# A change to a kernel

A Trainium2 kernel in raw Bass. Each change is traced through the code before it is run; then its result is given, and at the end why.

## The inputs

From the reference program:

~~~python
kernel_name = 'mk_seq_preln_d1_jaxref_r2_4bee9c'
~~~

The reference program's inputs, by name, type and shape:

~~~text
L0_attn_x: float32 [8, 1024, 512]
L0_attn_in_proj_w: float32 [2048, 512]
L0_attn_conv_w: float32 [1024, 1, 4]
L0_attn_conv_b: float32 [1024]
L0_attn_x_proj_w: float32 [33, 1024]
L0_attn_dt_w: float32 [1024, 1]
L0_attn_dt_b: float32 [1024]
L0_attn_A_log: float32 [16]
L0_attn_D_param: float32 [1024]
L0_attn_out_proj_w: float32 [512, 1024]
L0_ffn_rhs: float32 [512, 512]
~~~

## The kernel

This version passes the check below. Parts that the changes do not touch are left out, as marked.

~~~python
from contextlib import ExitStack
import numpy as np
import concourse.bass as bass
from concourse import mybir
F32 = mybir.dt.float32
BF16 = mybir.dt.bfloat16
I32 = mybir.dt.int32
ALU = mybir.AluOpType
ACT = mybir.ActivationFunctionType
AX = mybir.AxisListType
P = 128
BATCH, SEQ, D = 8, 1024, 512
DI = 1024
NS = 16
TAPS = 4
KD, KI = D // P, DI // P
HALF = 512
# ... lines 18 to 21 left out
NPROJ = 2 * NS + 1
NH = NS + 1
# ... lines 24 to 30 left out
ROUND = 12582912.0
# ... lines 32 to 43 left out
FRONT_ACT = ("xi0", "xi1", "xiT0", "tap3a", "xiT1", "tap3b", "z0", "xcT", "proj", "xc0", "abs", "exp", "over", "xc1",
# ... lines 45 to 47 left out
END_DVE = ("gate", "habs", "fixg", "flag", "fixed", "x2", "stats", "mean_var", "var_eps", "square", "refine", "rstd",
           "xn2", "amax", "scale", "inv", "scaled", "out")
END_ACT = ("yT0", "yT1", "log", "guess", "q_rounded", "q", "qT")
END_PE = ("hT", "yT0", "yT1", "flag", "attn", "qT", "ffn")
class Tile:
    def __init__(self, p, parity):
        self.p, self.parity = p, parity
        self.n = 2 * p + parity
    def shift(self, by):
        q = self.parity + by
        p = self.p + q // 2
# ... lines 59 to 74 stand in the diff
    return (tile, slot - by) if slot >= by else (tile.shift(-1), NS - by + slot)
def mamba_block(nc, x, w_in, conv_w, conv_b, w_x, dt_w, dt_b, a_log, d_skip, w_out, rhs_t, out):
    with ExitStack() as ctx:
        def sb(name, shape, dt=F32):
            return ctx.enter_context(nc.sbuf_tensor(name, shape, dt))
        def ps(name, shape, dt=F32):
            return ctx.enter_context(nc.psum_tensor(name, shape, dt))
        def sem(name):
            return ctx.enter_context(nc.semaphore(name))
        win = sb("win", [P, KD, 2 * DI])
# ... lines 85 to 88 left out
        dtw = sb("dtw", [P, DI])
        dtb = sb("dtb", [P, DI])
        dskip = sb("dskip", [P, DI])
        neg_a = sb("neg_a", [P, NS])
        pos_a = sb("pos_a", [P, NS])
        limit = sb("limit", [P, NS])
        ident = sb("ident", [P, P])
# ... lines 96 to 102 stand in the diff
        rq = sb("rq", [P, KD, D], BF16)
        rscale = sb("rscale", [P, D])
        rcol = sb("rcol", [P, KD])
        rinv = sb("rinv", [P, KD])
        curve = sb("curve", [P, 7])
        square_bias, below, above, ln_join, round_up, round_back, ln_top = (curve[:, i:i + 1] for i in range(7))
        xt = sb("xt", [P, D])
        nstat = sb("nstat", [P, 6])
        nmv = sb("nmv", [P, 2])
# ... lines 112 to 117 stand in the diff
        conv = sb("conv", [P, KI, P])
        xcT = sb("xcT", [P, KI, P])
        proj = sb("proj", [P, NPROJ])
        clast = sb("clast", [P, NS])
        gate = [sb(f"gate{i}", [P, DI]) for i in range(2)]
        crow = [sb(f"crow{i}", [P, NS]) for i in range(2)]
        brow = [sb(f"brow{i}", [P, NS]) for i in range(2)]
        ct = [sb(f"ct{i}", [NS, 2, P]) for i in range(2)]
        delta = [sb(f"delta{i}", [P, DI]) for i in range(2)]
        dx = [sb(f"dx{i}", [P, DI]) for i in range(2)]
        total = sb("total", [P, DI])
# ... lines 129 to 135 stand in the diff
        term = [sb(f"term{i}", [P, DI]) for i in range(2)]
        acc = [sb(f"acc{i}", [P, DI]) for i in range(2)]
        hrows = [sb(f"hrows{i}", [32 + NS, DI]) for i in range(2)]
# ... lines 139 to 145 stand in the diff
        fix_gated = sb("fix_gated", [P, KI])
        flag = sb("flag", [1, 2], I32)
        x2 = sb("x2", [P, D])
        xn2 = sb("xn2", [P, D])[:, :]
        estat = sb("estat", [P, 6])
# ... lines 151 to 158 stand in the diff
        carried = dt_lin
        hcarry = xi[32:32 + NS, :]
        dt_y = xi
# ... lines 162 to 172 stand in the diff
        eblocks4 = ebank[:, :].rearrange("p (k t) -> p k t", t=P)
        ends = ebank[:, 0:KI * NH].rearrange("p (k j) -> p k j", j=NH)
# ... lines 175 to 185 left out
        front_act = sem("front_act")
# ... lines 187 to 189 left out
        end_act = sem("end_act")
        end_pe = sem("end_pe")
# ... lines 192 to 198 stand in the diff
        decay_ready = sem("decay_ready")
        source_ready = sem("source_ready")
        state_ready = sem("state_ready")
        term_ready = sem("term_ready")
        added = sem("added")
# ... lines 204 to 207 left out
        state_full = sem("state_full")
# ... lines 209 to 213 left out
        carry_decays = sem("carry_decays")
        carry_products = sem("carry_products")
        carry_terms = sem("carry_terms")
# ... lines 217 to 222 left out
        def carry_at(tile, s=NS - 1):
            return (NS - 1) * tile.n + s
# ... lines 225 to 252 left out
        def _(sp):
            sp.dma_start(cw[:, :, :], conv_w.rearrange("(k p) t -> p k t", p=P)).then_inc(weights_loaded, 16)
            sp.dma_start(cb[:, :], conv_b).then_inc(weights_loaded, 16)
            sp.dma_start(neg_a[:, :], a_log.partition_broadcast(P)).then_inc(weights_loaded, 16)
            sp.dma_start(win[:, :, 0:DI], w_in.rearrange("(k p) e -> p k e", p=P)[:, :, 0:DI]).then_inc(weights_loaded, 16)
            sp.dma_start(win[:, :, DI:], w_in.rearrange("(k p) e -> p k e", p=P)[:, :, DI:]).then_inc(weights_loaded, 16)
# ... lines 259 to 284 left out
            def finish(t):
                save_last(t, NS - 1)
                with sp.If(other_carries(sp, t)):
                    wait(carry_cleared, t.n + 1)
                    for s in range(1, NS):
                        wait(carry_terms, carry_at(t, s))
                        sp.dma_start(hcarry[s:s + 1, :], carried[P - 1:P, :]).then_inc(carry_saved, 16)
# ... lines 292 to 297 left out
                wait(carry_products, carry_at(t))
                if earlier is not None:
                    wait(end_pe, at(END_PE, earlier, "hT"))
                    wait(hfirst_loaded, 16 * FIRST_PARTS * (t.n - 1))
                sp.dma_start(hend[t.parity], hmain[t.parity]).then_inc(hend_copied, 16)
            def load_first(t, part):
# ... lines 304 to 308 left out
                sp.dma_start(hfirst[part * rows:(part + 1) * rows, :],
                             hend[t.parity][0:1, :].unsqueeze(1).to_broadcast([1, rows, DI])).then_inc(hfirst_loaded, 16)
# ... lines 311 to 343 left out
            whole(sp, start, body, end)
            sp.wait_ge(out_stored, 16 * TILES)
# ... lines 346 to 352 stand in the diff
            for column, value in ((square_bias, SQUARE_BIAS), (below, -JOIN), (above, 1.0 + JOIN), (ln_join, 0.0),
                                  (round_up, ROUND), (round_back, -ROUND), (ln_top, LN_TOP)):
# ... lines 355 to 359 left out
            nc.gpsimd.memset(keep[:, :], 1.0).then_inc(consts_pool, 1)
            pool.wait_ge(consts_pool, 1)
# ... lines 362 to 370 stand in the diff
            pool.wait_ge(consts_pool, 2)
            nc.gpsimd.affine_select(out=last_marks[:, :], in_=last_marks[:, :], compare_op=ALU.not_equal, fill=-1.0, base=1 - P,
                                    pattern=[[0, NS]], channel_multiplier=1).then_inc(consts_pool, 1)
            pool.wait_ge(consts_pool, 3)
            def skip(t):
                earlier = t.shift(-2)
                pool.wait_ge(front_act, at(FRONT_ACT, t, "xc1"))
# ... lines 378 to 381 left out
                nc.gpsimd.tensor_tensor(acc[t.parity][:, :], xc[:, :], dskip[:, :], ALU.mult).then_inc(front_pool, 1)
            def limit_step(t, s):
# ... lines 384 to 387 left out
                user, old = before(t, s, 2)
                if user is not None:
                    pool.wait_ge(cum_ready, slot_at(user, old))
                if s == 2:
                    pool.wait_ge(abar_ready, t.n + 1)
                stand(pool)
# ... lines 394 to 415 stand in the diff
                    pool.wait_ge(added, slot_at(t, NS - 1))
                    for s in range(1, NS):
                        pool.wait_ge(carry_terms, carry_at(t, s))
                        if s > 1:
                            pool.wait_ge(carry_added, carry_at(t, s - 1))
                        stand(pool)
                        nc.gpsimd.tensor_tensor(a, a, carried[:, :], ALU.add).then_inc(carry_added, 1)
                    pool.wait_ge(carry_saved, 16 * carry_at(t))
                    pool.wait_ge(last_saved[0], ring_at(t, NS - 2))
                    pool.wait_ge(last_saved[1], ring_at(t, NS - 1))
                    pool.wait_ge(carry_added, carry_at(t))
                    stand(pool)
                    nc.gpsimd.tensor_tensor(hmain[t.parity], hmain[t.parity], hcarry, ALU.add).then_inc(carry_merged, 1)
# ... lines 429 to 435 left out
            def start():
                t = Tile(0, 0)
                skip(t)
# ... lines 439 to 446 stand in the diff
                if s == 0:
                    if prev2 is not None:
                        pool.wait_ge(end_dve, at(END_DVE, prev2, "inv"))
                elif s == 1:
                    pool.wait_ge(carry_in, t.n + 1)
                elif s == 3 and prev2 is not None:
                    pool.wait_ge(end_dve, at(END_DVE, prev2, "out"))
                elif s == 4 and prev is not None:
                    pool.wait_ge(end_dve, at(END_DVE, prev, "fixg"))
                elif s == 8 and more2:
                    pool.wait_ge(norm_dve, at(NORM_DVE, t.shift(2), "var_eps"))
                elif s == 15 and prev is not None:
                    pool.wait_ge(end_dve, at(END_DVE, prev, "rstd"))
# ... lines 460 to 478 stand in the diff
                        if s == 14:
                            skip(nxt)
            whole(pool, start, body, finish)
        @block.scalar
        def _(act):
# ... lines 484 to 486 left out
            nc.scalar.activation(ln_join, ln_join, ACT.Ln, bias=above)
            nc.scalar.activation(pos_a[:, :], neg_a[:, :], ACT.Exp).then_inc(consts_act, 1)
            for k in range(KD):
                act.wait_ge(consts_pe, k + 1)
                nc.scalar.activation(rq[:, k, :], fbank[:, 0:D // 2].bitcast(BF16), ACT.Copy).then_inc(consts_act, 1)
            act.wait_ge(consts_pe, KD + 1)
            nc.scalar.activation(rscale[:, :], ebank[:, :], ACT.Copy).then_inc(consts_act, 1)
            def guess_rstd(t, small, s, steps):
# ... lines 495 to 497 left out
                nc.scalar.activation(small[:, 2:3], small[:, 1:2], ACT.Exp, scale=-0.5).then_inc(s[1], 1)
            def norm_guess(t):
                guess_rstd(t, nsmall, (norm_dve, norm_act), (NORM_DVE, NORM_ACT))
            def norm_xnT(t):
                earlier = t.shift(-2)
                act.wait_ge(norm_pe, at(NORM_PE, t, "xnT"))
                if earlier is not None:
                    act.wait_ge(front_pe, at(FRONT_PE, earlier, "z1"))
                nc.scalar.activation(xnT[t.parity][:, :, :], eblocks4, ACT.Copy).then_inc(norm_act, 1)
            def evacuate(t, name, dst, src=None, func=ACT.Copy):
                act.wait_ge(front_pe, at(FRONT_PE, t, name))
                src = fbank[:, :] if src is None else src
                nc.scalar.activation(dst, src, func).then_inc(front_act, 1)
# ... lines 511 to 524 left out
            def front_tap3(t, h):
                prev, earlier = t.shift(-1), t.shift(-2)
                act.wait_ge(front_act, at(FRONT_ACT, t, f"xiT{h}"))
                if h == 0 and prev is not None:
                    act.wait_ge(front_dve, at(FRONT_DVE, prev, "delta"))
                if h == 0 and earlier is not None:
                    act.wait_ge(carry_added, carry_at(earlier))
                    act.wait_ge(carry_saved, 16 * carry_at(earlier))
                tap = TAPS - 1
                for k in range(4 * h, 4 * h + 4):
                    last = nc.scalar.activation(conv[:, k, :], xiT[:, k, tap:tap + P], ACT.Identity, bias=cb[:, k:k + 1],
                                                scale=cw[:, k, tap:tap + 1])
                last.then_inc(front_act, 1)
# ... lines 538 to 543 left out
            def gate_silu(t):
                act.wait_ge(front_act, at(FRONT_ACT, t, "z1"))
                nc.scalar.activation(gate[t.parity][:, :], gate[t.parity][:, :], ACT.Silu).then_inc(gate_ready, 1)
            def front_xcT(t):
                prev = t.shift(-1)
                act.wait_ge(front_dve, at(FRONT_DVE, t, "tap2b"))
                if prev is not None and prev.shift(-1) is not None:
                    act.wait_ge(end_pe, at(END_PE, prev.shift(-1), "yT1"))
                if prev is not None:
                    act.wait_ge(state_full, prev.n + 1)
                nc.scalar.activation(xcT[:, :, :], conv[:, :, :], ACT.Silu).then_inc(front_act, 1)
# ... lines 555 to 559 left out
            def front_abs(t):
                act.wait_ge(front_dve, at(FRONT_DVE, t, "dt_lin"))
                nc.scalar.activation(dt_y[:, :], dt_lin, ACT.Abs).then_inc(front_act, 1)
            def front_exp(t):
                act.wait_ge(front_act, at(FRONT_ACT, t, "abs"))
                nc.scalar.activation(dt_y[:, :], dt_y[:, :], ACT.Exp, scale=-1.0).then_inc(front_act, 1)
            def front_over(t):
                act.wait_ge(front_act, at(FRONT_ACT, t, "exp"))
                nc.scalar.activation(dt_over, dt_y[:, :], ACT.Relu, bias=below).then_inc(front_act, 1)
            def front_log(t):
                act.wait_ge(front_act, at(FRONT_ACT, t, "over"))
                nc.scalar.activation(dt_over, dt_over, ACT.Ln, bias=above).then_inc(front_act, 1)
            def front_square(t):
# ... lines 573 to 576 left out
                nc.scalar.activation(acc[t.parity][:, :], dt_y[:, :], ACT.Square, bias=square_bias, scale=SQUARE_SCALE)\
                    .then_inc(front_act, 1)
# ... lines 579 to 581 left out
            def front_ct(t):
                earlier = t.shift(-2)
                if earlier is not None:
                    act.wait_ge(end_pe, at(END_PE, earlier, "hT"))
                    act.wait_ge(carry_logs, carry_at(earlier))
                evacuate(t, "ct", ct[t.parity][:, :, :], fbank[0:NS, 0:2 * P].rearrange("s (a t) -> s a t", a=2))
# ... lines 588 to 594 stand in the diff
                act.wait_ge(front_pe, at(FRONT_PE, t, "xc1"))
                nc.scalar.activation(abar, step[0][:, :], ACT.Exp, scale=neg_a[:, 0:1]).then_inc(abar_ready, 1)
            def end_yT(t, h):
                act.wait_ge(end_pe, at(END_PE, t, f"yT{h}"))
                nc.scalar.activation(ygT[:, 4 * h:4 * h + 4, :], ebank[:, :].rearrange("p (k t) -> p k t", t=P),
                                     ACT.Copy).then_inc(end_act, 1)
            def end_guess(t):
                guess_rstd(t, esmall, (end_dve, end_act), (END_DVE, END_ACT))
            def end_q(t):
# ... lines 604 to 609 stand in the diff
                nc.scalar.activation(qT[:, :, :], ebank[:, 0:D // 2].bitcast(BF16).rearrange("p (k t) -> p k t", t=P),
                                     ACT.Copy).then_inc(end_act, 1)
            def decays(t, s):
                act.wait_ge(cum_ready, slot_at(t, s))
# ... lines 614 to 640 stand in the diff
                t = Tile(0, 0)
                norm_guess(t)
# ... lines 643 to 662 left out
                front_total(t, 1)
                front_ct(t)
# ... lines 665 to 680 stand in the diff
                        if s == 10:
# ... lines 682 to 695 stand in the diff
                        if s == 2:
                            front_xi(nxt, 1)
# ... lines 698 to 705 left out
                    if prev is not None:
                        if s in (4, 5):
# ... lines 708 to 715 stand in the diff
                        norm_guess(t.shift(2))
                    if more:
# ... lines 718 to 753 left out
        def _(pe):
            pe.wait_ge(consts_pool, 3)
            pe.wait_ge(consts_dve, 6)
            for k in range(KD):
# ... lines 758 to 760 left out
                for j in range(KD):
                    last = nc.tensor.transpose(turned[:, j * P:(j + 1) * P], rq_rows[:, j, k * P:(k + 1) * P], ident_bf[:, :])
# ... lines 763 to 769 stand in the diff
                k = FRONT_PE.index(name)
                if k > 0:
                    pe.wait_ge(front_act, at(FRONT_ACT, t, FRONT_PE[k - 1]))
                elif t.shift(-1) is not None:
                    pe.wait_ge(front_act, at(FRONT_ACT, t.shift(-1), "ct"))
            def turn4(src, bank=fbank):
                for j in range(4):
                    last = nc.tensor.transpose(bank[:, j * P:(j + 1) * P], src(j), ident[:, :])
                return last
            def norm_xnT(t):
                prev = t.shift(-1)
                pe.wait_ge(norm_dve, at(NORM_DVE, t, "xn"))
                if prev is not None:
                    pe.wait_ge(front_act, at(FRONT_ACT, prev, "total1"))
                turn4(lambda j: xn[:, j * P:(j + 1) * P], ebank).then_inc(norm_pe, 1)
            def front_in(t, name, col, part):
                if part == 0:
                    pe.wait_ge(norm_act, at(NORM_ACT, t, "xnT"))
                    front_free(t, name)
                for k in (2 * part, 2 * part + 1):
                    last = nc.tensor.matmul(fbank[:, :], xnT[t.parity][:, k, :], win[:, k, col:col + HALF],
                                            start=(k == 0), stop=(k == KD - 1))
                if part == 1:
                    last.then_inc(front_pe, 1)
            def front_xiT(t, h):
                front_free(t, f"xiT{h}")
                turn4(lambda j: xi[:, (4 * h + j) * P:(4 * h + j + 1) * P]).then_inc(front_pe, 1)
            def front_proj(t):
                pe.wait_ge(front_act, at(FRONT_ACT, t, "xcT"))
                front_free(t, "proj")
                for k in range(KI):
                    last = nc.tensor.matmul(fbank[:, 0:NPROJ], xcT[:, k, :], wx[:, k, :], start=(k == 0), stop=(k == KI - 1))
                last.then_inc(front_pe, 1)
# ... lines 803 to 805 left out
            def front_ct(t):
# ... lines 807 to 809 left out
                nc.tensor.transpose(fbank[0:NS, P:2 * P], clast[:, :], ident[:, :]).then_inc(front_pe, 1)
# ... lines 811 to 822 left out
            def end_free(t, name):
                k = END_PE.index(name)
                tile = t if k > 0 else t.shift(-1)
                if tile is not None:
                    s, steps, step_name = emptied[END_PE[k - 1]]
                    pe.wait_ge(s, at(steps, tile, step_name))
            def end_hT(t):
                pe.wait_ge(hend_copied, 16 * (t.n + 1))
                if t.shift(-1) is None:
                    pe.wait_ge(norm_act, at(NORM_ACT, t.shift(2), "xnT"))
                end_free(t, "hT")
                stand(pe)
                for k in range(KI):
                    last = nc.tensor.matmul(ends[:, k, :], hend[t.parity][:, k * P:(k + 1) * P], ct[t.parity][:, 1, P - NH:],
                                            start=True, stop=True)
# ... lines 838 to 844 stand in the diff
                for j in range(4):
                    last = nc.tensor.transpose(ebank[:, j * P:(j + 1) * P], yg[:, (4 * h + j) * P:(4 * h + j + 1) * P], ident[:, :])
                last.then_inc(end_pe, 1)
            def end_attn(t, part):
# ... lines 849 to 851 left out
                for k in (2 * part, 2 * part + 1):
                    last = nc.tensor.matmul(ebank[:, :], ygT[:, k, :], wout[:, k, :], start=(k == 0), stop=(k == KI - 1))
                if part == 3:
                    last.then_inc(end_pe, 1)
            def end_qT(t, turned_in=None, summed_in=None):
                if turned_in is not None:
                    pe.wait_ge(norm_act, at(NORM_ACT, turned_in, "xnT"))
                if summed_in is not None:
                    pe.wait_ge(front_act, at(FRONT_ACT, summed_in, "total1"))
                pe.wait_ge(end_act, at(END_ACT, t, "q"))
                end_free(t, "qT")
                turned = ebank[:, 0:D // 2].bitcast(BF16)
                for j in range(KD):
                    last = nc.tensor.transpose(turned[:, j * P:(j + 1) * P], q_bf[:, j * P:(j + 1) * P], ident_bf[:, :])
                last.then_inc(end_pe, 1)
            def end_ffn(t):
                end_free(t, "ffn")
                for k in range(KD):
                    last = nc.tensor.matmul(ebank[:, :], qT[:, k, :], rq[:, k, :], start=(k == 0), stop=(k == KD - 1))
# ... lines 871 to 891 stand in the diff
                with pe.If(other_carries(pe, t)):
                    pe.wait_ge(term_ready, slot_at(t, NS - 1))
                    stand(pe)
# ... lines 895 to 905 stand in the diff
                    skip_carries(pe, t, carry_sums)
                    skip_carries(pe, t, carry_products)
            def start():
                t = Tile(0, 0)
                norm_xnT(t)
                for h in range(2):
                    front_in(t, f"xi{h}", h * HALF, 0)
                    front_in(t, f"xi{h}", h * HALF, 1)
                front_xiT(t, 0)
                front_xiT(t, 1)
                front_in(t, "z0", DI, 0)
                front_in(t, "z0", DI, 1)
# ... lines 918 to 920 left out
                front_in(t, "z1", DI + HALF, 0)
                front_in(t, "z1", DI + HALF, 1)
                front_total(t, 0)
                front_total(t, 1)
# ... lines 925 to 942 stand in the diff
                        if s in (1, 2):
                            front_in(nxt, "xi1", HALF, s - 1)
                        if s in (3, 4):
                            front_xiT(nxt, s - 3)
                    if prev2 is not None:
                        if s == 0:
                            end_qT(prev2, nxt if more else None, t)
# ... lines 950 to 960 left out
                    if more:
# ... lines 962 to 967 left out
                        if s in (11, 12):
                            front_in(nxt, "z1", DI + HALF, s - 11)
# ... lines 970 to 973 left out
                            front_ct(nxt)
                    if prev is not None and s in (9, 10, 11):
# ... lines 976 to 982 stand in the diff
                finish(t)
                end_qT(t.shift(-1))
# ... lines 985 to 995 left out
        def _(dve):
            def done(ins, s, value):
                ins.then_inc(s, 1)
                dve.wait_ge(s, value)
# ... lines 1000 to 1006 left out
            for k in range(KD):
                last = nc.vector.tensor_scalar(rhs_sb[:, k, :], rhs_sb[:, k, :], rinv[:, k:k + 1], ROUND, ALU.mult, ALU.add)
            done(last, consts_dve, 4)
            nc.vector.tensor_scalar(rq_rows, rhs_sb, -ROUND, None, ALU.add).then_inc(consts_dve, 1)
            dve.wait_ge(consts_act, 1)
            done(nc.vector.reciprocal(limit[:, :], pos_a[:, :]), limit_ready, 1)
            nc.vector.tensor_scalar(limit[:, :], limit[:, :], -LN_EPS, None, ALU.mult).then_inc(limit_ready, 1)
            nc.vector.tensor_scalar(neg_a[:, :], pos_a[:, :], -1.0, None, ALU.mult).then_inc(consts_dve, 1)
            for j in range(KD):
                nc.vector.tensor_scalar(rdiags[j], ident[:, :], rcol[:, j:j + 1], None, ALU.mult).then_inc(consts_dve, 1)
            dve.wait_ge(consts_act, KD + 2)
            def moments(t, src, stats, mv, small, s, steps):
# ... lines 1019 to 1021 left out
                nc.vector.tensor_scalar(small[:, 0:1], mv[:, 1:2], NORM_EPS, None, ALU.add).then_inc(s, 1)
# ... lines 1023 to 1035 left out
            def norm_xn(t):
# ... lines 1037 to 1039 left out
                if prev is not None:
                    dve.wait_ge(norm_pe, at(NORM_PE, prev, "xnT"))
# ... lines 1042 to 1050 left out
            def front_tap(t, tap, h):
# ... lines 1052 to 1054 left out
                for k in range(4 * h, 4 * h + 4):
                    last = nc.vector.scalar_tensor_tensor(out=conv[:, k, :], in0=xiT[:, k, tap:tap + P],
# ... lines 1057 to 1099 left out
            def front_dx(t):
# ... lines 1101 to 1105 left out
                nc.vector.tensor_tensor(dx[t.parity][:, :], delta[t.parity][:, :], xc[:, :], ALU.mult).then_inc(front_dve, 1)
            def carry_first(t):
# ... lines 1108 to 1110 left out
                nc.vector.scalar_tensor_tensor(out=abar, in0=abar, scalar=keep[:, bass.ds(t.p, 1)], in1=hfirst[:, :],
                                               op0=ALU.mult, op1=ALU.mult).then_inc(carry_in, 1)
            def end_gate(t):
                dve.wait_ge(added, slot_at(t, NS - 1))
                dve.wait_ge(carry_added, carry_at(t))
                dve.wait_ge(gate_ready, t.n + 1)
                nc.vector.tensor_tensor(yg, acc[t.parity][:, :], gate[t.parity][:, :], ALU.mult).then_inc(end_dve, 1)
            def end_h(t):
                dve.wait_ge(end_pe, at(END_PE, t, "hT"))
                dve.wait_ge(gate_row_loaded, GATE_ROW * (t.n + 1))
                nc.vector.tensor_reduce(hm[:, 0:1], ends[:, :, 1:NS], AX.XY, ALU.max, apply_absolute_value=True).then_inc(end_dve, 1)
                nc.vector.tensor_tensor(fix_gated[:, :], ends[:, :, NS], gate_last[:, :], ALU.mult).then_inc(end_dve, 1)
            def end_fixed(t):
                dve.wait_ge(end_act, at(END_ACT, t, "yT1"))
                dve.wait_ge(end_dve, at(END_DVE, t, "fixg"))
                nc.vector.tensor_tensor(ygT[:, :, P - 1], ygT[:, :, P - 1], fix_gated[:, :], ALU.add).then_inc(end_dve, 1)
            def end_flag(t):
                dve.wait_ge(carry_added, carry_at(t))
                dve.wait_ge(carry_decays, carry_at(t))
                dve.wait_ge(carry_saved, 16 * carry_at(t))
                dve.wait_ge(carry_products, carry_at(t))
                dve.wait_ge(end_pe, at(END_PE, t, "flag"))
# ... lines 1133 to 1135 left out
            def end_x2(t):
                dve.wait_ge(end_pe, at(END_PE, t, "attn"))
                dve.wait_ge(residual_loaded, 16 * (t.n + 1))
                nc.vector.tensor_tensor(x2[:, :], ebank[:, :], xres[:, :], ALU.add).then_inc(end_dve, 1)
# ... lines 1140 to 1145 left out
            def end_scale(t):
# ... lines 1147 to 1153 left out
                done(nc.vector.tensor_scalar(esmall[:, 6:7], esmall[:, 6:7], 1e-12, 1.0 / INT8_MAX, ALU.max, ALU.mult),
                     end_dve, at(END_DVE, t, "scale"))
                nc.vector.reciprocal(esmall[:, 7:8], esmall[:, 6:7]).then_inc(end_dve, 1)
            def end_out(t):
                dve.wait_ge(end_pe, at(END_PE, t, "ffn"))
                done(nc.vector.scalar_tensor_tensor(out=res[:, :], in0=ebank[:, :], scalar=esmall[:, 6:7], in1=rscale[:, :],
                                                    op0=ALU.mult, op1=ALU.mult), end_dve, at(END_DVE, t, "scaled"))
                nc.vector.tensor_tensor(res[:, :], res[:, :], x2[:, :], ALU.add).then_inc(end_dve, 1)
            def source_of(t, s):
                if s == 0:
                    dve.wait_ge(front_dve, at(FRONT_DVE, t, "dx"))
                user, old = before(t, s, 2)
# ... lines 1166 to 1172 stand in the diff
                if user is not None:
                    dve.wait_ge(added, slot_at(user, old))
                    dve.wait_ge(last_saved[s % 2], ring_at(user, old))
                dve.wait_ge(decay_ready, slot_at(t, s))
# ... lines 1177 to 1184 stand in the diff
                if s == 0:
                    dve.wait_ge(front_pool, at(FRONT_POOL, t, "skip"))
                else:
                    dve.wait_ge(added, slot_at(t, s - 1))
                dve.wait_ge(term_ready, slot_at(t, s))
                nc.vector.tensor_tensor(sums, sums, term[s % 2][:, :], ALU.add).then_inc(added, 1)
            def finish(t):
                with dve.If(other_carries(dve, t)):
                    for s in range(1, NS):
                        if s > 1:
                            dve.wait_ge(carry_added, carry_at(t, s - 1))
# ... lines 1196 to 1208 stand in the diff
            def start():
                t = Tile(0, 0)
# ... lines 1211 to 1225 left out
                source_of(t, 0)
            def body(t, more, more2):
                prev, nxt = t.shift(-1), t.shift(1)
                prev2 = prev.shift(-1) if prev is not None else None
                for s in range(NS):
                    if s > 0:
# ... lines 1232 to 1241 stand in the diff
                        add(prev, NS - 1)
                    if s == 0:
# ... lines 1244 to 1248 left out
                    if more and s == 3:
# ... lines 1250 to 1284 left out
                    if prev is not None:
# ... lines 1286 to 1288 left out
                            end_moments(prev)
                        if s == 14:
# ... lines 1291 to 1296 stand in the diff
                finish(t)
                end_out(t.shift(-1))
# ... lines 1299 to 1334 left out
~~~

## The check

Each version is built for the chip and then run in the instruction-level simulator with its race detector on. The run must end, and the outputs must be finite and agree with the reference within bounds. A version can fail by a data race, a semaphore race, a deadlock, NaN or inf, wrong values, a read of memory that it has not written, or a refusal by the build. The simulator fills memory that was never written with NaN and refuses most reads of bytes that still belong to an earlier tile.

## Change 1, to the kernel above

~~~diff
--- before.py
+++ after.py
@@ -59,16 +59,12 @@
         return None if isinstance(p, int) and p < 0 else Tile(p, q % 2)
     def row(self):
         return self.parity * PARITY_ROWS + self.p * P
-ROOM_POOL = (0, 1, 2, 3, 4, 5, 6, 7, 8, 9, 10, 11, 12, 13, 14, 15)
 AFTER_FRONT = {5: "tap1a", 6: "tap0b", 7: "halo_out", 10: "dt_lin", 11: "under", 12: "log1p", 13: "delta", 14: "dx"}
 EXP_AND_LN = "natural_log_exp_and_others"
 def at(steps, tile, name):
     return tile.n * len(steps) + steps.index(name) + 1
 def slot_at(tile, slot):
     return tile.n * NS + slot + 1
-def room_at(tile, slot):
-    same = [s for s in range(NS) if (s in ROOM_POOL) == (slot in ROOM_POOL)]
-    return tile.n * len(same) + same.index(slot) + 1
 def ring_at(tile, slot):
     return 16 * (NS // 2 * tile.n + slot // 2 + 1)
 def before(tile, slot, by):
@@ -96,7 +92,6 @@
         ident_bf = sb("ident_bf", [P, P], BF16)
         tri_before = sb("tri_before", [P, P])
         tri_upto = sb("tri_upto", [P, P])
-        ones = sb("ones", [P, P])
         not_last = sb("not_last", [P, 1])
         last_marks = sb("last_marks", [P, NS])
         keep = sb("keep", [P, PAIRS])
@@ -112,6 +107,7 @@
         nsmall = sb("nsmall", [P, 5])
         xn = sb("xn", [P, D])
         xnT = [sb(f"xnT{i}", [P, KD, P]) for i in range(2)]
+        ones = xnT[1][:, 0, :]
         xi = sb("xi", [P, DI])
         xiT = sb("xiT", [P, KI, TAPS - 1 + P])
         halo = [sb(f"halo{i}", [P, KI, TAPS - 1]) for i in range(2)]
@@ -129,7 +125,7 @@
         ygT = sb("ygT", [P, KI, P])
         over = sb("over", [P, KI, P])
         step = [sb(f"step{i}", [P, DI]) for i in range(2)]
-        room = sb("room", [P, DI])
+        room = [sb(f"room{i}", [P, DI]) for i in range(2)]
         sources = sb("sources", [P, 2, DI])
         source = [sources[:, i, :] for i in range(2)]
         decay = [sb(f"decay{i}", [P, DI]) for i in range(4)]
@@ -139,7 +135,6 @@
         hend = [hrows[i][0:NS, :] for i in range(2)]
         hmain = [hrows[i][32:32 + NS, :] for i in range(2)]
         hfirst = sb("hfirst", [P, DI])
-        csel = sb("csel", [NS, P])
         xres = sb("xres", [P, D])
         hm = sb("hm", [P, 1])
         gate_last = sb("gate_last", [P, KI])
@@ -151,8 +146,8 @@
         emv = sb("emv", [P, 2])
         esmall = sb("esmall", [P, 8])
         q_bf = sb("q_bf", [P, D], BF16)
-        qT = sb("qT", [P, KD, P], BF16)
         res = xres
+        qT = q_bf[:, :].rearrange("p (k t) -> p k t", t=P)
         flat = "p k t -> p (k t)"
         xc = xiT[:, :, :].rearrange(flat)[:, 0:DI]
         dt_lin = conv[:, :, :].rearrange(flat)
@@ -162,11 +157,14 @@
         dt_over = over[:, :, :].rearrange(flat)
         yg = xcT[:, :, :].rearrange(flat)
         abar = xcT[:, :, :].rearrange(flat)
+        csel = xi[0:NS, 0:P]
         rhs_sb = sources[:, :, :].rearrange("p a (b n) -> p (a b) n", n=D)
         rq_rows = dt_over.bitcast(BF16).rearrange("p (k n) -> p k n", k=KD)
         rdiags = [xi[:, j * P:(j + 1) * P] for j in range(KD)]
-        cum = [ps(f"cum{i}", [P, DI]) for i in range(2)]
-        state = ps("state", [P, DI])
+        cum = ps("cum", [P, DI])
+        state = [ps(f"state{i}", [P, DI]) for i in range(2)]
+        growth = state
+        carry_state = state[1]
         fbank = ps("fbank", [P, HALF])
         ebank = ps("ebank", [P, HALF])
         blocks4 = fbank[:, :].rearrange("p (k t) -> p k t", t=P)
@@ -192,7 +190,6 @@
         residual_loaded = sem("residual_loaded")
         out_stored = sem("out_stored")
         step_ready = sem("step_ready")
-        room_ready = sem("room_ready")
         limited = sem("limited")
         cum_ready = sem("cum_ready")
         growth_ready = sem("growth_ready")
@@ -346,7 +343,7 @@
         @block.gpsimd
         def _(pool):
             nc.gpsimd.memset(flag[:, :], 0)
-            nc.gpsimd.memset(ones[:, :], 1.0)
+            nc.gpsimd.memset(ones, 1.0)
             nc.gpsimd.memset(ident[:, :], 0.0)
             nc.gpsimd.memset(hfirst[:, :], 0.0)
             nc.gpsimd.memset(last_marks[:, :], 0.0)
@@ -362,9 +359,9 @@
             nc.gpsimd.memset(keep[:, 0:PAIRS:CHUNKS], 0.0)
             nc.gpsimd.affine_select(out=ident[:, :], in_=ident[:, :], compare_op=ALU.not_equal, fill=1.0, base=0,
                                     pattern=[[-1, P]], channel_multiplier=1)
-            nc.gpsimd.affine_select(out=tri_before[:, :], in_=ones[:, :], compare_op=ALU.is_gt, fill=0.0, base=0,
+            nc.gpsimd.affine_select(out=tri_before[:, :], in_=ones, compare_op=ALU.is_gt, fill=0.0, base=0,
                                     pattern=[[1, P]], channel_multiplier=-1)
-            nc.gpsimd.affine_select(out=tri_upto[:, :], in_=ones[:, :], compare_op=ALU.is_ge, fill=0.0, base=0,
+            nc.gpsimd.affine_select(out=tri_upto[:, :], in_=ones, compare_op=ALU.is_ge, fill=0.0, base=0,
                                     pattern=[[1, P]], channel_multiplier=-1)
             nc.gpsimd.affine_select(out=last_marks[:, :], in_=last_marks[:, :], compare_op=ALU.not_equal, fill=1.0, base=NH - P,
                                     pattern=[[-1, NS]], channel_multiplier=1).then_inc(consts_pool, 1)
@@ -394,22 +391,24 @@
                 nc.gpsimd.tensor_scalar(step[s % 2][:, :], delta[t.parity][:, :], limit[:, s:s + 1], 0.0,
                                         ALU.min, ALU.max).then_inc(step_ready, 1)
             def limit_sum(t, s):
-                if s == ROOM_POOL[0]:
+                if s == 0:
                     pool.wait_ge(front_act, at(FRONT_ACT, t, "total1"))
-                user, old = before(t, s, 1)
+                user, old = before(t, s, 2)
                 if user is not None:
                     pool.wait_ge(growth_ready, slot_at(user, old))
                 stand(pool)
-                nc.gpsimd.tensor_scalar(room[:, :], total[:, :], limit[:, s:s + 1], 0.0,
+                nc.gpsimd.tensor_scalar(room[s % 2][:, :], total[:, :], limit[:, s:s + 1], 0.0,
                                         ALU.min, ALU.max).then_inc(limited, 1)
             def finish(t):
                 with pool.If(other_carries(pool, t)):
                     a = acc[t.parity][:, :]
                     if isinstance(t.n, int) and t.n == TILES - 1:
                         pool.wait_ge(step_ready, slot_at(t, NS - 1))
+                        pool.wait_ge(limited, slot_at(t, NS - 1))
                     else:
                         pool.wait_ge(front_dve, at(FRONT_DVE, t.shift(1), "delta"))
                         pool.wait_ge(step_ready, slot_at(t.shift(1), 3))
+                        pool.wait_ge(limited, slot_at(t.shift(1), 2))
                     stand(pool)
                     nc.gpsimd.memset(hcarry, 0.0).then_inc(carry_cleared, 1)
                     pool.wait_ge(carry_cleared, t.n + 1)
@@ -439,8 +438,7 @@
                 for s in range(3):
                     limit_step(t, s)
                 for s in range(2):
-                    if s in ROOM_POOL:
-                        limit_sum(t, s)
+                    limit_sum(t, s)
             def turn(t, s, more, more2):
                 prev, nxt = t.shift(-1), t.shift(1)
                 prev2 = prev.shift(-1) if prev is not None else None
@@ -460,19 +458,19 @@
                 elif s in AFTER_FRONT and more:
                     pool.wait_ge(front_dve, at(FRONT_DVE, nxt, AFTER_FRONT[s]))
                 else:
-                    pool.wait_ge(source_ready, slot_at(t, s))
+                    pool.wait_ge(added, slot_at(t, s - 2))
             def body(t, more, more2):
                 prev, nxt = t.shift(-1), t.shift(1)
                 for s in range(NS):
                     turn(t, s, more, more2)
-                    if s + 2 < NS and s + 2 in ROOM_POOL:
-                        limit_sum(t, s + 2)
-                    if more and s + 2 >= NS and s + 2 - NS in ROOM_POOL:
-                        limit_sum(nxt, s + 2 - NS)
                     if s + 3 < NS:
                         limit_step(t, s + 3)
                     elif more:
                         limit_step(nxt, s + 3 - NS)
+                    if s + 2 < NS:
+                        limit_sum(t, s + 2)
+                    elif more:
+                        limit_sum(nxt, s + 2 - NS)
                     if s == 0 and prev is not None:
                         finish(prev)
                     if more:
@@ -588,7 +586,7 @@
             def front_total(t, h):
                 prev = t.shift(-1)
                 if prev is not None:
-                    act.wait_ge(growth_ready, slot_at(prev, NS - 1))
+                    act.wait_ge(limited, slot_at(prev, NS - 1))
                 evacuate(t, f"total{h}", total[:, h * HALF:(h + 1) * HALF], (fbank, ebank)[h][:, :])
             def decay_once(t):
                 act.wait_ge(step_ready, slot_at(t, 0))
@@ -604,6 +602,8 @@
                 act.wait_ge(end_dve, at(END_DVE, t, "inv"))
                 nc.scalar.activation(xn2, xn2, ACT.Identity, bias=round_up, scale=esmall[:, 7:8]).then_inc(end_act, 1)
                 act.wait_ge(end_act, at(END_ACT, t, "q_rounded"))
+                if t.shift(-1) is not None:
+                    act.wait_ge(end_pe, at(END_PE, t.shift(-1), "ffn"))
                 nc.scalar.activation(q_bf[:, :], xn2, ACT.Identity, bias=round_back).then_inc(end_act, 1)
             def end_qT(t):
                 act.wait_ge(end_pe, at(END_PE, t, "qT"))
@@ -614,27 +614,20 @@
                 user, old = before(t, s, 4)
                 if user is not None:
                     act.wait_ge(term_ready, slot_at(user, old))
-                nc.scalar.activation(decay[s % 4][:, :], cum[s % 2][:, :], ACT.Exp, scale=neg_a[:, s:s + 1]).then_inc(decay_ready, 1)
-            def rooms(t, s):
-                if s == min(x for x in range(NS) if x not in ROOM_POOL):
-                    act.wait_ge(front_act, at(FRONT_ACT, t, "total1"))
-                user, old = before(t, s, 1)
+                nc.scalar.activation(decay[s % 4][:, :], cum[:, :], ACT.Exp, scale=neg_a[:, s:s + 1]).then_inc(decay_ready, 1)
+            def growths(t, s):
+                user, old = before(t, s, 2)
                 if user is not None:
-                    act.wait_ge(growth_ready, slot_at(user, old))
-                nc.scalar.activation(room[:, :], total[:, :], ACT.Relu, bias=ln_top, scale=neg_a[:, s:s + 1]).then_inc(room_ready, 1)
-            def growths(t, s):
-                act.wait_ge(decay_ready, slot_at(t, s))
-                if s in ROOM_POOL:
-                    act.wait_ge(limited, room_at(t, s))
-                    nc.scalar.activation(cum[s % 2][:, :], room[:, :], ACT.Exp, scale=pos_a[:, s:s + 1]).then_inc(growth_ready, 1)
-                else:
-                    act.wait_ge(room_ready, room_at(t, s))
-                    nc.scalar.activation(cum[s % 2][:, :], room[:, :], ACT.Exp, bias=ln_top, scale=-1.0).then_inc(growth_ready, 1)
+                    act.wait_ge(term_ready, slot_at(user, old))
+                if s == 1 and t.shift(-1) is not None:
+                    act.wait_ge(carry_terms, carry_at(t.shift(-1)))
+                act.wait_ge(limited, slot_at(t, s))
+                nc.scalar.activation(growth[s % 2][:, :], room[s % 2][:, :], ACT.Exp, scale=pos_a[:, s:s + 1]).then_inc(growth_ready, 1)
             def finish(t):
                 with act.If(other_carries(act, t)):
                     for s in range(1, NS):
                         act.wait_ge(carry_sums, carry_at(t, s))
-                        nc.scalar.activation(carried[:, :], state[:, :], ACT.Exp).then_inc(carry_decays, 1)
+                        nc.scalar.activation(carried[:, :], carry_state[:, :], ACT.Exp).then_inc(carry_decays, 1)
                 with act.Else():
                     skip_carries(act, t, carry_decays)
             def start():
@@ -665,16 +658,15 @@
                 norm_guess(t.shift(1))
                 norm_xnT(t.shift(1))
                 decay_once(t)
-                for s in range(2):
-                    if s not in ROOM_POOL:
-                        rooms(t, s)
-                    decays(t, s)
-                    growths(t, s)
+                decays(t, 0)
+                growths(t, 0)
+                decays(t, 1)
             def body(t, more, more2):
                 prev, nxt = t.shift(-1), t.shift(1)
                 prev2 = prev.shift(-1) if prev is not None else None
                 for s in range(NS):
                     ahead, slot = (t, s + 2) if s + 2 < NS else (nxt, s + 2 - NS)
+                    grown, grown_slot = (t, s + 1) if s + 1 < NS else (nxt, 0)
                     if s == 0 and prev2 is not None:
                         end_q(prev2)
                     if more:
@@ -682,14 +674,14 @@
                             front_exp(nxt)
                         if s == 11:
                             front_square(nxt)
-                        if s == 15:
+                        if s == 14:
                             decay_once(nxt)
                     if more or s + 2 < NS:
-                        if slot not in ROOM_POOL:
-                            rooms(ahead, slot)
                         decays(ahead, slot)
                     if s == 0 and prev is not None:
                         finish(prev)
+                    if more or s + 1 < NS:
+                        growths(grown, grown_slot)
                     if more:
                         if s == 0:
                             front_xi(nxt, 0)
@@ -708,8 +700,6 @@
                             end_yT(prev, s - 4)
                         if s == 14:
                             end_guess(prev)
-                    if more or s + 2 < NS:
-                        growths(ahead, slot)
                     if prev2 is not None and s == 0:
                         end_qT(prev2)
                     if more2 and s == 8:
@@ -763,7 +753,7 @@
                 last.then_inc(consts_pe, 1)
             for j in range(KD):
                 pe.wait_ge(consts_dve, 7 + j)
-                last = nc.tensor.matmul(ebank[:, j * P:(j + 1) * P], ones[:, :], rdiags[j], start=True, stop=True)
+                last = nc.tensor.matmul(ebank[:, j * P:(j + 1) * P], ones, rdiags[j], start=True, stop=True)
             last.then_inc(consts_pe, 1)
             pe.wait_ge(consts_act, KD + 2)
             def front_free(t, name):
@@ -838,7 +828,7 @@
                 last.then_inc(end_pe, 1)
             def end_flag(t):
                 end_free(t, "flag")
-                nc.tensor.matmul(ebank[0:1, 0:1], hm[:, 0:1], ones[:, 0:1], start=True, stop=True).then_inc(end_pe, 1)
+                nc.tensor.matmul(ebank[0:1, 0:1], hm[:, 0:1], tri_upto[:, P - 1:P], start=True, stop=True).then_inc(end_pe, 1)
             def end_yT(t, h):
                 pe.wait_ge(end_dve, at(END_DVE, t, "gate"))
                 end_free(t, f"yT{h}")
@@ -871,21 +861,18 @@
                 last.then_inc(end_pe, 1)
             def cumulate(t, s):
                 pe.wait_ge(step_ready, slot_at(t, s))
-                user, old = before(t, s, 2)
+                user, old = before(t, s, 1)
                 if user is not None:
-                    pe.wait_ge(source_ready, slot_at(user, old))
+                    pe.wait_ge(decay_ready, slot_at(user, old))
                 for h in range(2):
                     cols = slice(h * HALF, (h + 1) * HALF)
-                    last = nc.tensor.matmul(cum[s % 2][:, cols], tri_before[:, :], step[s % 2][:, cols], start=True, stop=True)
+                    last = nc.tensor.matmul(cum[:, cols], tri_before[:, :], step[s % 2][:, cols], start=True, stop=True)
                 last.then_inc(cum_ready, 1)
             def states(t, s):
                 pe.wait_ge(source_ready, slot_at(t, s))
-                user, old = before(t, s, 1)
-                if user is not None:
-                    pe.wait_ge(term_ready, slot_at(user, old))
                 for h in range(2):
                     cols = slice(h * HALF, (h + 1) * HALF)
-                    last = nc.tensor.matmul(state[:, cols], tri_upto[:, :], source[s % 2][:, cols], start=True, stop=True)
+                    last = nc.tensor.matmul(state[s % 2][:, cols], tri_upto[:, :], source[s % 2][:, cols], start=True, stop=True)
                 last.then_inc(state_ready, 1)
             def finish(t):
                 halves = (slice(0, HALF), slice(HALF, DI))
@@ -895,11 +882,11 @@
                     for s in range(1, NS):
                         pe.wait_ge(carry_logs, carry_at(t, s))
                         for cols in halves:
-                            last = nc.tensor.matmul(state[:, cols], tri_upto[:, :], carried[:, cols], start=True, stop=True)
+                            last = nc.tensor.matmul(carry_state[:, cols], tri_upto[:, :], carried[:, cols], start=True, stop=True)
                         last.then_inc(carry_sums, 1)
                         pe.wait_ge(carry_decays, carry_at(t, s))
                         for cols in halves:
-                            last = nc.tensor.matmul(state[:, cols], csel[:, :], hend[t.parity][:, cols], start=True, stop=True)
+                            last = nc.tensor.matmul(carry_state[:, cols], csel, hend[t.parity][:, cols], start=True, stop=True)
                         last.then_inc(carry_products, 1)
                     pe.wait_ge(carry_terms, carry_at(t))
                 with pe.Else():
@@ -925,18 +912,19 @@
                 front_ct(t)
                 norm_xnT(t.shift(1))
                 front_in(t.shift(1), "xi0", 0, 0)
-                cumulate(t, 0)
-                cumulate(t, 1)
+                for s in range(3):
+                    cumulate(t, s)
             def body(t, more, more2):
                 prev, nxt = t.shift(-1), t.shift(1)
                 prev2 = prev.shift(-1) if prev is not None else None
                 for s in range(NS):
-                    if s + 2 < NS:
-                        cumulate(t, s + 2)
-                    elif more:
-                        cumulate(nxt, s + 2 - NS)
+                    states(t, s)
                     if s == 0 and prev is not None:
                         finish(prev)
+                    if s + 3 < NS:
+                        cumulate(t, s + 3)
+                    elif more:
+                        cumulate(nxt, s + 3 - NS)
                     if more:
                         if s == 0:
                             front_in(nxt, "xi0", 0, 1)
@@ -976,7 +964,6 @@
                         end_attn(prev, s - 8)
                     if more2 and s == 15:
                         front_in(t.shift(2), "xi0", 0, 0)
-                    states(t, s)
                     if more2 and s == 14:
                         norm_xnT(t.shift(2))
             def end(t):
@@ -1166,7 +1153,7 @@
                 if user is not None:
                     dve.wait_ge(state_ready, slot_at(user, old))
                 dve.wait_ge(growth_ready, slot_at(t, s))
-                nc.vector.scalar_tensor_tensor(out=source[s % 2], in0=cum[s % 2][:, :], scalar=brow[t.parity][:, s:s + 1],
+                nc.vector.scalar_tensor_tensor(out=source[s % 2], in0=growth[s % 2][:, :], scalar=brow[t.parity][:, s:s + 1],
                                                in1=dx[t.parity][:, :], op0=ALU.mult, op1=ALU.mult).then_inc(source_ready, 1)
             def term_of(t, s):
                 user, old = before(t, s, 2)
@@ -1177,8 +1164,8 @@
                 dve.wait_ge(state_ready, slot_at(t, s))
                 if s == 0:
                     dve.wait_ge(carry_in, t.n + 1)
-                    done(nc.vector.tensor_tensor(state[:, :], state[:, :], abar, ALU.add), state_full, t.n + 1)
-                nc.vector.scalar_tensor_tensor(out=term[s % 2][:, :], in0=state[:, :], scalar=crow[t.parity][:, s:s + 1],
+                    done(nc.vector.tensor_tensor(state[s % 2][:, :], state[s % 2][:, :], abar, ALU.add), state_full, t.n + 1)
+                nc.vector.scalar_tensor_tensor(out=term[s % 2][:, :], in0=state[s % 2][:, :], scalar=crow[t.parity][:, s:s + 1],
                                                in1=decay[s % 4][:, :], op0=ALU.mult, op1=ALU.mult).then_inc(term_ready, 1)
             def add(t, s):
                 sums = acc[t.parity][:, :]
@@ -1196,13 +1183,13 @@
                             dve.wait_ge(carry_saved, 16 * carry_at(t, s - 1))
                             dve.wait_ge(carry_products, carry_at(t, s - 1))
                         stand(dve)
-                        nc.vector.tensor_scalar(csel[:, :], ct[t.parity][:, 0, :], ident[0:NS, s:s + 1],
+                        nc.vector.tensor_scalar(csel, ct[t.parity][:, 0, :], ident[0:NS, s:s + 1],
                                                 keep[0:NS, bass.ds(t.p, 1)], ALU.mult, ALU.mult)
                         nc.vector.tensor_scalar(carried[:, :], delta[t.parity][:, :], neg_a[:, s:s + 1], LN_EPS,
                                                 ALU.mult, ALU.max).then_inc(carry_logs, 1)
                         dve.wait_ge(carry_products, carry_at(t, s))
                         stand(dve)
-                        nc.vector.tensor_tensor(carried[:, :], state[:, :], carried[:, :], ALU.mult).then_inc(carry_terms, 1)
+                        nc.vector.tensor_tensor(carried[:, :], carry_state[:, :], carried[:, :], ALU.mult).then_inc(carry_terms, 1)
                 with dve.Else():
                     skip_carries(dve, t, carry_logs)
                     skip_carries(dve, t, carry_terms)
@@ -1232,10 +1219,6 @@
                         term_of(t, s - 1)
                     elif prev is not None:
                         term_of(prev, NS - 1)
-                    if s + 1 < NS:
-                        source_of(t, s + 1)
-                    elif more:
-                        source_of(nxt, 0)
                     if s > 0:
                         add(t, s - 1)
                     elif prev is not None:
@@ -1291,6 +1274,10 @@
                             end_refine(prev)
                         if s == 15:
                             end_scale(prev)
+                    if s + 1 < NS:
+                        source_of(t, s + 1)
+                    elif more:
+                        source_of(nxt, 0)
             def end(t):
                 term_of(t, NS - 1)
                 add(t, NS - 1)
~~~

### Trace

1. Hunks in order.
- `ROOM_POOL` and `room_at` go.
- `ones` becomes `xnT[1][:, 0, :]`.
- `room` becomes two buffers.
- `csel` becomes `xi[0:NS, 0:P]`; `qT` becomes a view of `q_bf`.
- PSUM: `cum` single, `state` double, `growth = state`, `carry_state = state[1]`.
- `room_ready` goes.
- Pool: `limit_sum` ring of 2, two added `limited` waits in `finish`, `turn` paces on `added`, steps are issued before sums.
- ACT: `front_total` waits `limited`; `end_q` waits `ffn`; `rooms` goes; `growths` writes `growth`, one slot ahead; `decay_once` moves to s=14.
- PE: the flag matmul uses `tri_upto[:, P - 1:P]`; `cumulate` runs three ahead and waits `decay_ready`; `states` moves first and drops its `term_ready` wait.
- DVE: `source_of` moves to the end of the trip and reads `growth`; `csel` and `carry_state` are renamed.

2. Space. PSUM: `cum` 4 KiB is 2 banks, `state` 2 × 2 banks, `fbank` 1, `ebank` 1, so 8 of 8. SBUF per partition, taking the left-out `wx`, `wout`, `cw`, `cb` at the shapes their uses imply and `keep` at 32 columns:
- weights and dt rows through `dskip`: 62656; constants through `keep`: 64836; through `curve`: 71040.
- through `xnT`: 79284; `xi`, `xiT`, `halo`: 87764; `conv`, `xcT`, `proj`, `clast`: 96152.
- gates through `dx`: 123032; `total`, `ygT`, `over`: 135320; `step`, `room`: 151704.
- `sources`, `decay`: 176280; `term`, `acc`, `hrows`: 200856; `hfirst`, `xres`: 207000; the rest with `q_bf`: 212260.

The Trainium skill's SBUF page gives about 208 KiB usable, about 212,800 bytes. About 550 remain; rounding small tensors to 32 bytes adds about 220. It fits.

3. Does `ones` in `xnT[1]` die too early? Its readers are Pool's two `affine_select`s and PE's `rscale` matmul. PE starts after `consts_pool` 3. ACT runs `act.wait_ge(consts_pe, KD + 1)` before `rscale`, and its first write of `xnT[1]` is `norm_xnT` of tile 1, later on the same queue. Closed. The flag matmul needs a ones column: `tri_upto` keeps k ≤ m, so column 127 is ones in all 128 rows.

4. `qT` over `q_bf`: ACT's `end_qT` waits `end_pe` "qT", whose increment sits on the last transpose, so all of `q_bf` has been read. The next `end_q` overwrites what `ffn` reads, and the added `act.wait_ge(end_pe, at(END_PE, t.shift(-1), "ffn"))` covers that. 512 bf16 = KD × P, so the shapes match.

5. `csel` in `xi`, rows 0-15. Against `hcarry` (rows 32-47) it is disjoint. Before the write: DVE's `finish(t-1)` follows `source_of(t, 0)`, which waited `front_dve` "dx" of t, after "delta"; the dt chain in `xi` has been consumed. Rewriting within the carry loop waits `carry_products` of s-1. Afterwards: could `front_xi(nxt, 0)` on ACT overwrite it while PE reads? At s=0 ACT issues `growths(t, 1)` first, which waits `carry_terms` of `carry_at(t-1)`; that follows `carry_products` 15. Closed by a printed line. The matmul operands `csel` and `hend` both start at partition 0.

6. The `growth`/`state` bank through one slot, s=7, `state[1]`. ACT's `growths` waits `term_ready` of slot 5, then writes fp32 to PSUM, which is legal. DVE's `source_of` waits `growth_ready` 7 and reads. PE's `states` waits `source_ready` 7 and overwrites with `start=True`, so stale written-bits do not matter. DVE's `term_of` waits `state_ready` 7. The dropped `term_ready` wait on PE survives through source, growth, term of slot 5. No two engines meet in a bank. Slot 0 adds `abar` in place with `done`, then reads. One PSUM input each.

7. Carries use `state[1]`. The last user is slot 15 of t-1, and PE waits `term_ready` 15 before its first carry matmul. Slot 1 of t writes only after `carry_terms` 15 and, for the skip branch, after `term_ready` of (t-1, 15). Slot 0 of t uses `state[0]`. Between carries, PE waits `carry_logs` s, which DVE issues after `carry_added` s-1. Clean.

8. Single `cum`: `cumulate(s)` waits `decay_ready` s-1, and `decays` waits `cum_ready`. `step[s % 2]` is rewritten after `cum_ready` s-2; for s=2 also after `abar_ready`, covering `decay_once`'s read. `room[s % 2]` waits `growth_ready` s-2. `total`'s only readers are now the `limit_sum`s, and `front_total` waits `limited` 15 of the previous tile, matching the Pool count 16n+16.

9. Deadlock at the start: Pool issues steps 0, 1, 2, then sums 0, 1. Step 2 needs `cum_ready` 0 and `abar_ready` 1. ACT's `decay_once` needs only step 0 and "xc1" and precedes `growths(t, 0)`. PE's cum 1 needs decay 0, and cum 2 needs decay 1, both issued by ACT's start. No cycle.

10. Middle trip s=7: PE `states(7)` uses the source from DVE's trip 6; that needs growth 7 from ACT's trip 6, needing sum 7 from Pool's trip 5 and term 5 from DVE's trip 6, issued first there. ACT `decays(9)` needs cum 9 from PE's trip 6. PE `cumulate(10)` needs step 10 from Pool's trip 7 and decay 9 from ACT's trip 7. Pool trip 9 waits `added` slot 7, issued in DVE's trip 8. All edges point backwards. The `else` with `s - 2` is never reached for s=0 or 1.

11. Wrap. Pool trip 14 issues step (nxt, 1) before sum (nxt, 0), which waits "total1". Is `front_total` issued on ACT before `growths(nxt, 0)` at s=15? Its trip is left out; the old code issued `growths(nxt, 0)` in s=14, needing the same sum, so the unchanged call is no later than s=14. `decay_once(nxt)` at s=14 needs step (nxt, 0), Pool's trip 13, and "xc1", which precedes the later front steps. Step (nxt, 2), Pool's trip 15, needs it, so the move helps.

12. Trip 0 with `finish(t-1)`: PE does `states(t, 0)` first, its source coming from DVE's previous trip 15. Pool has already issued step (t, 3) and sum (t, 2), so its added waits are on its own past work. ACT's `decays(t, 2)` needs cum (t, 2), PE's previous trip 15. On the last tile, Pool waits slot 15 of both counters, all issued.

13. Weighing: no fault found. The riskiest access is `growths(t, 1)` on `state[1]` beside the carry path, closed by `act.wait_ge(carry_terms, carry_at(t.shift(-1)))`. What remains is the narrow SBUF margin and trip positions in left-out lines. A pass is forecast.

Verdict before the run: it passes the check (chance of passing: 83 in 100).

### Result

The version passed the check.

## Why change 1 passed

A near version deadlocked:

~~~text
DeadlockException: Deadlock detected!
simulate(): machine quiescent with 14 timeline(s) still parked — deadlock:
  Core 0: ACT waits for an instruction of its own.
  The program has branches, so an instruction said to be still to come may never run.
  Core 0: ACT is stuck at I-3814 (EventSemaphore, just before kernel.py:506): growth_ready (Sem122) is 15 and must be >= 16. ACT I-3827 (Activation, kernel.py:623) would add 1, but comes 9 instructions after this wait, on the same engine; 112 more instructions would add to it.
[cut]
~~~

From that version to this one:

~~~diff
--- before.py
+++ after.py
@@ -405,7 +405,9 @@
                     if isinstance(t.n, int) and t.n == TILES - 1:
                         pool.wait_ge(step_ready, slot_at(t, NS - 1))
+                        pool.wait_ge(limited, slot_at(t, NS - 1))
                     else:
                         pool.wait_ge(front_dve, at(FRONT_DVE, t.shift(1), "delta"))
                         pool.wait_ge(step_ready, slot_at(t.shift(1), 3))
+                        pool.wait_ge(limited, slot_at(t.shift(1), 2))
                     stand(pool)
                     nc.gpsimd.memset(hcarry, 0.0).then_inc(carry_cleared, 1)
@@ -585,5 +587,5 @@
                 prev = t.shift(-1)
                 if prev is not None:
-                    act.wait_ge(growth_ready, slot_at(prev, NS - 1))
+                    act.wait_ge(limited, slot_at(prev, NS - 1))
                 evacuate(t, f"total{h}", total[:, h * HALF:(h + 1) * HALF], (fbank, ebank)[h][:, :])
             def decay_once(t):
~~~

The change could most easily have broken at the handover of `total`. ACT now issues `growths` only one slot ahead, in trip s of slot s+1, so `growths(t, 15)` comes in trip 14. It used to come in trip 13.

The near version still had `front_total` wait for `growth_ready` of the previous tile's slot 15. Its message says the semaphore is 15, must be 16, and that the ACT activation which would add 1 comes 9 instructions later on ACT. Value 15 means that slot 14, issued in trip 13, is done. The call is in left-out lines; with the printed trip order, the wait likely stands in trip 13, before trip 14's growth. ACT waits on itself.

The passing line is `act.wait_ge(limited, slot_at(prev, NS - 1))`. By the code, the readers of `total` are Pool's `limit_sum`s, which increment `limited`. Pool issues sum 15 in trip 13, and it needs growth 13, which ACT issues in trip 12. So no cycle forms, and `total` is rewritten only after its last read.

The deciding rule, that a wait cannot be met by a later increment on its own in-order queue, comes from the message and the code. The two `limited` waits added in Pool's `finish` are not tied to this message; their separate effect is not run.

On a chip. No chip run of this version is shown, and a pass in the simulator leaves that open.

The trace in hindsight. The forecast was right. Step 8 decided it: `total` is read only by the `limit_sum`s, and `limited` at 16n+16 marks the last of them. It did not ask whether that wait could close a cycle on ACT, nor what keeping `growth_ready` would have done. Step 10's trip pattern holds on recount: growth s+1 in trip s, sum s+2 in trip s. The byte total of 212260 in step 2 recounts too, given its stated shapes for left-out tensors. Step 11 rested on the left-out call to `front_total`; its bound, no later than trip 14, fits the message. The result settles the SBUF margin and the trip positions as far as build and simulator go.

To carry over. When a producer is moved later on an in-order queue, check each wait on its semaphore issued from that same queue, and make a buffer's reuse wait on the instruction that actually reads it last.
